# A change to a kernel

A Trainium2 kernel in Tile. Each change is traced through the code before it is run; then its result is given, and at the end why.

## The inputs

From the reference program:

~~~python
kernel_name = 'mk_adaln_attn_ffn_d1_seqx_r4_3b4c06'
~~~

The reference program's inputs, by name, type and shape:

~~~text
x: float32 [32, 64, 1024]
itok_B_0_2: int32 [32]
itok_B_0_7: int32 [32]
L0_cond_W: float32 [1024, 1024]
L0_cond_lora_A: float32 [5, 1024, 32]
L0_cond_lora_B_w: float32 [1024, 32]
L0_attn_w_qkv: float32 [1536, 1024]
L0_attn_b_qkv: float32 [1536]
L0_attn_w_o: float32 [1024, 1024]
L0_attn_b_o: float32 [1024]
L0_cond2_W: float32 [1024, 1024]
L0_cond2_Wr: float32 [8, 1024]
L0_cond2_A: float32 [8, 16, 1024]
L0_cond2_B: float32 [8, 1024, 16]
L0_ffn_W_base: float32 [1024, 1024]
L0_ffn_b_base: float32 [1024]
L0_ffn_W_router: float32 [8, 1024]
L0_ffn_A: float32 [8, 16, 1024]
L0_ffn_B: float32 [8, 1024, 16]
~~~

## The kernel

This version passes the check below.

~~~python
import math
from contextlib import ExitStack
from functools import partial
import numpy as np
import concourse.bacc as bacc
import concourse.bass as bass
import concourse.tile as tile
from concourse import mybir
from concourse._compat import with_exitstack
from concourse.bass_utils import run_bass_kernel_spmd
F32 = mybir.dt.float32
I32 = mybir.dt.int32
AF = mybir.ActivationFunctionType
ALU = mybir.AluOpType
AX = mybir.AxisListType
P = 128
D = 1024
KC = D // P
B, S = 32, 64
T = B * S
HD, NH, NKV = 32, 32, 8
E, R = 8, 16
NL, LR = 5, 32
TH = T // 2
BH = TH // S
NT = TH // P
NS = TH // 512
BS = 512 // S
WG = 256
NQ = D + 2 * NKV * HD
NF = D + E * R + E
SCALE = 1.0 / math.sqrt(HD)
_C = {}
_n = 0
for _name, _w in (
    ("ident", P),
    ("cos", S),
    ("sin", S),
    ("mask", S),
    ("parts", 2 * E),
    ("stack", P),
    ("em8", E),
    ("row", 1),
    ("biases", 10 + 2 * KC),
    ("bv", NKV * HD),
):
    _C[_name] = slice(_n, _n + _w)
    _n += _w
NCONST = _n
def constants():
    c = np.zeros((P, NCONST), np.float32)
    p = np.arange(P)
    c[:, _C["ident"]] = np.eye(P)
    inv = np.float32(1.0) / np.float32(10000.0) ** (np.arange(0, HD, 2, dtype=np.float32) / np.float32(HD))
    ang = np.arange(S, dtype=np.float32)[None, :] * inv.astype(np.float32)[(p % HD) // 2][:, None]
    c[:, _C["cos"]] = np.cos(ang)
    c[:, _C["sin"]] = np.sin(ang) * np.where(p % 2 == 0, -1.0, 1.0)[:, None]
    c[:, _C["mask"]] = np.where(np.arange(S)[None, :] <= (p % S)[:, None], 0.0, -1e20)
    c[:, _C["parts"]] = (p % 32)[:, None] == np.arange(2 * E)[None, :]
    c[:, _C["stack"]] = (p % LR)[:, None] == (p % LR)[None, :]
    c[:, _C["em8"]] = np.arange(E) - E
    c[:, _C["row"]] = p[:, None]
    return c
@with_exitstack
def block_kernel(ctx: ExitStack, tc: tile.TileContext, a, out: bass.AP):
    nc = tc.nc
    PSUM = bass.MemoryType.PSUM
    const = ctx.enter_context(tc.tile_pool(name="const", bufs=1))
    xp = ctx.enter_context(tc.tile_pool(name="xp", bufs=1))
    wp = ctx.enter_context(tc.tile_pool(name="wp", bufs=2))
    scratch = ctx.enter_context(tc.tile_pool(name="scratch", bufs=1, space=bass.MemoryType.DRAM))
    tp = ctx.enter_context(tc.tile_pool(name="tp", bufs=11))
    sm = ctx.enter_context(tc.tile_pool(name="sm", bufs=4))
    psum = ctx.enter_context(tc.tile_pool(name="psum", bufs=5, space=PSUM))
    def ps_tile(name):
        return psum.tile([P, 512], F32, tag="ps", name=name)
    def group_bank(name):
        return psum.tile([P, 512], F32, tag="bank", name=name, bufs=3)
    def tmp(name):
        return tp.tile([P, 512], F32, tag="t", name=name)
    def small(name):
        return sm.tile([P, NT, E], F32, tag="small", name=name, bufs=12)
    cst = const.tile([P, NCONST], F32, tag="consts", name="consts")
    ident, parts = cst[:, _C["ident"]], cst[:, _C["parts"]]
    stack = cst[:, _C["stack"]]
    cos, sin = cst[:, _C["cos"]], cst[:, _C["sin"]]
    mask = cst[:, _C["mask"]]
    em8, row = cst[:, _C["em8"]], cst[:, _C["row"]]
    biases, bv = cst[:, _C["biases"]], cst[:, _C["bv"]]
    index = const.tile([P, B + B // 2], I32, tag="index", name="index")
    def load_x(hf):
        t = [xp.tile([P, TH], F32, tag=f"x{kc}", name=f"x{kc}_{hf}") for kc in range(KC)]
        for kc in range(KC):
            nc.sync.dma_start(t[kc], a["xT"][kc, :, hf * TH : (hf + 1) * TH])
        return t
    in_order = ctx.enter_context(ExitStack())
    in_order.enter_context(
        tc.manual_schedule(
            engines={mybir.EngineType.SP, mybir.EngineType.PE, mybir.EngineType.DVE}
        )
    )
    bqk, bo, bb = biases[:, 0:10], biases[:, 10 : 10 + KC], biases[:, 10 + KC :]
    lab = const.tile([P, B], F32, tag="lab", name="lab")
    wrap = const.tile([P, B], F32, tag="wrap", name="wrap")
    rows_of = const.tile([P, B], I32, tag="rows_of", name="rows_of")
    lang = const.tile([P, B // 2], F32, tag="lang", name="lang")
    lbias = const.tile([P, B // 2, E], F32, tag="lbias", name="lbias")
    def labels_and_languages():
        nc.vector.tensor_copy(lab, index[:, :B])
        nc.vector.tensor_scalar(wrap, lab, 0.0, float(NL), ALU.is_lt, ALU.mult)
        nc.vector.tensor_add(lab, lab, wrap)
        nc.vector.tensor_scalar(lab, lab, 0.0, float(NL - 1), ALU.max, ALU.min)
        nc.vector.tensor_scalar(lab, lab, float(P), row, ALU.mult, ALU.add)
        nc.vector.tensor_copy(rows_of, lab)
        nc.vector.tensor_copy(lang, index[:, B:])
        nc.vector.tensor_scalar(lang, lang, float(E), None, ALU.subtract)
        nc.vector.tensor_tensor(
            lbias,
            em8.unsqueeze(1).to_broadcast([P, B // 2, E]),
            lang.unsqueeze(2).to_broadcast([P, B // 2, E]),
            ALU.is_equal,
        )
        nc.vector.tensor_scalar(lbias, lbias, 5.0, None, ALU.mult)
    H = KC // 2
    def by_sequence(m):
        return m.rearrange("p (b t) -> p b t", t=S)
    def weight_sums(w, name, s=None):
        h = w.shape[1] // 2
        a11, a12 = w[:, :h, :P], w[:, h:, :P]
        a21, a22 = w[:, :h, P:], w[:, h:, P:]
        if s is None:
            s = wp.tile([P, 4, h, P], F32, tag="s", name=f"s_{name}")
        nc.gpsimd.tensor_add(s[:, 0], a21, a22)
        nc.gpsimd.tensor_sub(s[:, 1], s[:, 0], a11)
        nc.gpsimd.tensor_sub(s[:, 2], a11, a21)
        nc.gpsimd.tensor_sub(s[:, 3], a12, s[:, 1])
        return s
    def column_sums(t, b, cols, which=range(4)):
        t1, t2, t3, t4 = (None if x is None else cols(x) for x in t)
        for j in which:
            if j == 0:
                nc.vector.tensor_sub(t1, b(0, 1), b(0, 0))
            elif j == 1:
                nc.vector.tensor_sub(t2, b(1, 1), t1)
            elif j == 2:
                nc.vector.tensor_sub(t3, b(1, 1), b(0, 1))
            else:
                nc.vector.tensor_sub(t4, b(1, 0), t2)
    class Columns:
        def __init__(self, b, n, h, tiles):
            self.b, self.n, self.h, self.tiles = b, n, h, tiles
        def make(self, kc, which=range(4)):
            whole = len(self.b(kc, 0).shape) == 2
            column_sums(
                [t and t[kc] for t in self.tiles],
                lambda i, c: self.b(i * self.h + kc, c),
                lambda t: t[:, : self.n] if whole else by_sequence(t),
                which,
            )
        def __call__(self, j, kc):
            return self.tiles[j][kc][:, : self.n]
    def columns(name, pool, b, n, h=H):
        tiles = [pool.tile([P, h, 512], F32, tag=f"sum{j}", name=f"sum{j}_{name}") for j in range(4)]
        return Columns(b, n, h, [[t[:, kc, :] for kc in range(h)] for t in tiles])
    def all_column_sums(name, pool, b, n):
        t = columns(name, pool, b, n)
        for j in range(4):
            for kc in range(H):
                t.make(kc, (j,))
        return t
    class Group:
        def __init__(self, name, w, s, t, out, extra=None, known=None, bank=group_bank, late=False):
            self.name, self.out, self.extra, self.known, self.late = name, out, extra, known, late
            self.n, self.b, self.new = t.n, t.b, bank
            h = self.h = w.shape[1] // 2
            self.weights = {"11": w[:, :h, :P], "12": w[:, h:, :P], "22": w[:, h:, P:]}
            for j in range(4):
                self.weights[f"s{j + 1}"] = s[:, j]
            self.t = t
        def right(self, x, kc):
            if x[0] == "t":
                return self.t(int(x[1]) - 1, kc)
            return self.b((int(x[0]) - 1) * self.h + kc, int(x[1]) - 1)
        def bank(self, x):
            return self.new(f"{self.name}_{x}")[:, : self.n]
        def sum(self, x):
            return tmp(f"{self.name}_{x}")[:, : self.n]
        tail = None
        def mult(self, ps, left, right, first=False):
            for kc in range(self.h):
                nc.tensor.matmul(
                    ps,
                    self.weights[left][:, kc, :],
                    self.right(right, kc),
                    start=first and kc == 0,
                    stop=kc == self.h - 1,
                    skip_group_check=True,
                )
            if self.tail is not None:
                lhs, rhs = self.tail(left, right)
                nc.tensor.matmul(ps, lhs, rhs, start=False, stop=True, skip_group_check=True)
        def more(self, ps, r, c):
            if self.extra is not None:
                for lhs, rhs in self.extra(r, c):
                    nc.tensor.matmul(ps, lhs, rhs, start=False, stop=True, skip_group_check=True)
        def tell(self, r, c, add):
            if self.known is not None:
                self.known(r, c, add)
        def p1(self):
            self.x, self.add10 = self.bank("x"), self.sum("p1")
            self.mult(self.x, "11", "11", True)
            nc.scalar.copy(self.add10, self.x)
            self.tell(1, 0, self.add10)
        def p6(self):
            self.y, self.add01 = self.bank("y"), self.sum("u1")
            self.mult(self.y, "s2", "t2", True)
            nc.vector.tensor_add(self.add01, self.y, self.add10)
            self.tell(0, 1, self.add01)
        def p5(self):
            self.z = self.bank("z")
            self.mult(self.z, "s1", "t1", True)
            if not self.late:
                self.more(self.z, 1, 1)
        def p7(self):
            self.mult(self.y, "s3", "t3")
            self.add11 = self.sum("u2")
            nc.vector.tensor_add(self.add11, self.y, self.add10)
            self.tell(1, 1, self.add11)
        def out11(self):
            self.out(1, 1, self.z, self.add11)
        def p2(self):
            self.mult(self.x, "12", "21")
            if not self.late:
                self.out00()
        def out00(self):
            self.more(self.x, 0, 0)
            self.out(0, 0, self.x, None)
        def p3(self):
            self.mult(self.z, "s4", "22")
            self.more(self.z, 0, 1)
            self.out(0, 1, self.z, self.add01)
        def p4(self):
            self.mult(self.y, "22", "t4")
            if not self.late:
                self.out10()
        def out10(self):
            self.more(self.y, 1, 0)
            self.out(1, 0, self.y, self.add10)
        MAIN = ("p1", "p6", "p5", "p7", "out11", "p2", "p3", "p4")
        EARLY = ("p1", "p2", "p6", "p5", "p7", "out11", "p4", "p3")
        def main(self):
            for step in self.MAIN:
                getattr(self, step)()
        def early(self):
            for step in self.EARLY:
                getattr(self, step)()
        def without_extra(self):
            for step in (self.p1, self.p6, self.p5, self.p7, self.p2, self.p4):
                step()
        def with_extra(self):
            self.more(self.z, 1, 1)
            self.out11()
            self.out00()
            self.p3()
            self.out10()
    class RankGroup(Group):
        def __init__(self, name, w, s, t, out, rank):
            super().__init__(name, w, s, t, out, late=True)
            self.rank = rank
        def rows(self, ps, r, c, at):
            lhs, rhs = self.rank(r, c, slice(at * LR, (at + 1) * LR))
            nc.tensor.matmul(ps, lhs, rhs, start=False, stop=True, skip_group_check=True)
        def together(self):
            for at, (ps, r, c) in enumerate(((self.x, 0, 0), (self.y, 1, 0), (self.z, 1, 1))):
                self.rows(ps, r, c, at)
            self.out11()
            self.out(0, 0, self.x, None)
        def p4(self):
            self.mult(self.y, "22", "t4")
            self.out(1, 0, self.y, self.add10)
        def p3(self):
            self.mult(self.z, "s4", "22")
            self.rows(self.z, 0, 1, 3)
            self.out(0, 1, self.z, self.add01)
        def main(self, begun=0):
            steps = (self.p1, self.p6, self.p5, self.p7, self.p2, self.together, self.p4, self.p3)
            for step in steps[begun:]:
                step()
    def load_w(from_, name):
        w = wp.tile([P, KC, WG], F32, tag="w", name=f"w_{name}")
        nc.sync.dma_start(w, from_)
        return w
    hp = ctx.enter_context(tc.tile_pool(name="hp", bufs=2))
    def gathered(hf, s, new, n):
        tiles = []
        for b0 in range(0, BS, n):
            t = new(f"a1_{hf}_{s}_{b0}")
            for b in range(n):
                at = hf * BH + s * BS + b0 + b
                nc.gpsimd.indirect_dma_start(
                    t[:, b, :],
                    None,
                    a["a1"],
                    bass.IndirectOffsetOnAxis(ap=rows_of[:, at : at + 1], axis=0),
                )
            tiles.append(t)
        return tiles
    def ranks(hf, s, x, tiles, low):
        n = BS // len(tiles)
        ps = ps_tile(f"h_{hf}_{s}")
        rows = tmp(f"rows_{hf}_{s}")
        def half(i):
            for b in range(BS):
                for g in range(4):
                    kc = i * 4 + g
                    nc.tensor.matmul(
                        ps[g * LR : (g + 1) * LR, b * S : (b + 1) * S],
                        tiles[b // n][:, b % n, kc * LR : (kc + 1) * LR],
                        x[kc][:, (s * BS + b) * S : (s * BS + b + 1) * S],
                        start=(i, b) == (0, 0),
                        stop=i == 1,
                        skip_group_check=True,
                    )
            if i == 1:
                nc.scalar.mul(rows, ps, 0.5)
        def stacked():
            ps = ps_tile(f"low_{hf}_{s}")
            nc.tensor.matmul(ps, stack, rows, start=True, stop=True)
            nc.scalar.copy(low[:, s * 512 : (s + 1) * 512], ps)
        return lambda: half(0), lambda: half(1), stacked
    def new_low(hf):
        return hp.tile([P, TH], F32, tag="hw", name=f"low_{hf}")
    later = []
    def done_later():
        while later:
            later.pop(0)()
    cqkv = scratch.tile([P, KC, NQ], F32, tag="cqkv", name="cqkv")
    cffn = scratch.tile([P, KC, NF], F32, tag="cffn", name="cffn")
    b1q = const.tile([P, NQ], F32, tag="b1q", name="b1q")
    b1d = const.tile([P, 5, P], F32, tag="b1d", name="b1d")
    b2s = scratch.tile([P, NF], F32, tag="b2s", name="b2s")
    wos = scratch.tile([P, 8, 4, 2, P], F32, tag="wos", name="wos")
    def differences(dst, src, n):
        v = src[:, : n * 2 * P].rearrange("p (g r o) -> p g r o", r=2, o=P)
        nc.gpsimd.tensor_sub(dst, v[:, :, 0, :], v[:, :, 1, :])
    with tc.tile_pool(name="gen", bufs=1) as gen:
        def low_rows(name, low, right, n, dst):
            for at in range(0, n, 512):
                m = min(512, n - at)
                ps = ps_tile(f"{name}_{at}")
                for kc in range(KC):
                    nc.tensor.matmul(
                        ps[:, :m], low[:, kc, :], right[:, kc, at : at + m],
                        start=kc == 0, stop=kc == KC - 1,
                    )
                rows = tmp(f"{name}o_{at}")
                nc.scalar.copy(rows[:, :m], ps[:, :m])
                nc.scalar.dma_start(dst[:, at : at + m], rows[:, :m])
        def rank_rows(name, low, right, n, dst):
            banks = {at: ps_tile(f"{name}_{at}") for at in range(0, n, 512)}
            def stacked(at, rows):
                ps = ps_tile(f"{name}s_{at}")
                nc.tensor.matmul(ps, stack, rows, start=True, stop=True)
                nc.scalar.copy(dst[:, at : at + 512], ps)
            def half(i):
                for at, ps in banks.items():
                    for g in range(4):
                        kc = i * H + g
                        nc.tensor.matmul(
                            ps[g * LR : (g + 1) * LR], low[:, kc, :], right[:, kc, at : at + 512],
                            start=i == 0, stop=i == 1,
                        )
                    if i == 1:
                        rows = tmp(f"{name}o_{at}")
                        nc.scalar.copy(rows, ps)
                        later.append(lambda at=at, rows=rows: stacked(at, rows))
            return lambda: half(0), lambda: half(1)
        def halves(right, n):
            return lambda kc, c: right[:, kc, c * n // 2 : (c + 1) * n // 2]
        def sums_of(name, right, n):
            t = Columns(halves(right, n), n // 2, H, [None] * 4)
            def make(*which):
                for j in which:
                    s = gen.tile([P, H, 512], F32, tag=f"sum{j}", name=f"sum{j}_{name}")
                    t.tiles[j] = [s[:, kc, :] for kc in range(H)]
                    for kc in range(H):
                        t.make(kc, (j,))
            return t, make
        def multiply(name, inner, t, n, dst, at, diagonal=False, first=(), order=None, after={}):
            h = n // 2
            ws, groups = list(first), {}
            def load(g):
                while len(ws) <= min(g, 3):
                    ws.append(load_w(a[inner][len(ws)], f"{name}{len(ws)}"))
            def out(g, r, c, ps, add):
                o = tmp(f"{name}{g}{r}{c}")[:, :h]
                if add is None:
                    nc.scalar.copy(o, ps)
                else:
                    nc.vector.tensor_add(o, ps, add)
                if diagonal and r == c:
                    d = o[:, g * P : (g + 1) * P]
                    nc.vector.tensor_add(d, d, ident)
                nc.scalar.dma_start(dst[:, g + r * H, at + c * h : at + (c + 1) * h], o)
            done = list(order) if order is not None else [(0, step) for step in Group.EARLY]
            done += [(g, step) for g in range(done[-1][0] + 1, 4) for step in Group.MAIN]
            for g, step in done:
                if g not in groups:
                    load(g + 1)
                    s = weight_sums(ws[g], f"{name}{g}")
                    groups[g] = Group(f"{name}{g}", ws[g], s, t, partial(out, g))
                getattr(groups[g], step)()
                if (g, step) in after:
                    after[g, step](ws[g])
        wq = gen.tile([P, KC, D], F32, tag="right", name="wq")
        wkv = gen.tile([P, KC, NQ - D], F32, tag="wkv", name="wkv")
        w3 = gen.tile([P, KC, D], F32, tag="right", name="w3")
        w3x = gen.tile([P, KC, NF - D], F32, tag="w3x", name="w3x")
        b1 = gen.tile([P, KC, LR], F32, tag="b1", name="b1")
        w0, w1 = (wp.tile([P, KC, WG], F32, tag="w", name=f"w_cq{g}") for g in range(2))
        first_half, second_half = slice(0, H), slice(H, KC)
        for half in (first_half, second_half):
            nc.sync.dma_start(w0[:, half], a["w1"][0, :, half])
            for kc in range(half.start, half.stop):
                nc.sync.dma_start(wq[:, kc, :], a["wqkv"][:, kc, :D])
                if kc == 0:
                    nc.sync.dma_start(b1, a["b1"])
            nc.sync.dma_start(w1[:, half], a["w1"][1, :, half])
        nc.sync.dma_start(index, a["index"])
        nc.sync.dma_start(cst, a["consts"])
        b1q_rows = rank_rows("b1q", b1, wq, D, b1q)
        t_cq = columns("cq", gen, halves(wq, D), 512)
        for which in ((0, 1), (2, 3)):
            for kc in range(H):
                t_cq.make(kc, which)
        labels_and_languages()
        t_ckv, make_ckv = sums_of("ckv", wkv, NQ - D)
        t_cf, make_cf = sums_of("cf", w3, D)
        first_pass = {}
        def gather_first(s):
            tags = iter(("w_os", "s_os"))
            first_pass[s] = gathered(
                0, s, lambda name: gen.tile([P, 4, KC * LR], F32, tag=next(tags), name=name), 4
            )
        def load_first(w):
            b1q_rows[1]()
            first_pass["x"], first_pass["low"] = load_x(0), new_low(0)
            gather_first(0)
        def first_ranks(s):
            *halves_of_ranks, stacked = ranks(0, s, first_pass["x"], first_pass[s], first_pass["low"])
            for step in halves_of_ranks:
                step()
            later.append(stacked)
            if s == 0:
                gather_first(1)
        def load_kv(w):
            nc.sync.dma_start(wkv, a["wqkv"][:, :, D:])
            done_later()
        multiply(
            "cq", "w1", t_cq, D, cqkv, 0, first=(w0, w1),
            order=[
                *((0, "p1"), (1, "p1"), (0, "p2"), (1, "p2"), (0, "p6"), (0, "p5"), (0, "p7"), (1, "p6")),
                *((0, "out11"), (0, "p4"), (0, "p3"), (1, "p5"), (1, "p7"), (1, "out11"), (1, "p4"), (1, "p3")),
            ],
            after={
                (0, "p1"): lambda w: b1q_rows[0](),
                (0, "p2"): load_first,
                (0, "p6"): lambda w: done_later(),
                (1, "p3"): load_kv,
                (2, "p7"): lambda w: first_ranks(0),
                (2, "p4"): lambda w: done_later(),
                (3, "p7"): lambda w: first_ranks(1),
                (3, "out11"): lambda w: make_ckv(0, 1, 2),
                (3, "p4"): lambda w: done_later(),
            },
        )
        b1kv_rows = rank_rows("b1kv", b1, wkv, NQ - D, b1q[:, D:])
        b1kv_rows[0]()
        make_ckv(3)
        def load_w3(w):
            nc.sync.dma_start(w3, a["w3"][:, :, :D])
            nc.sync.dma_start(w3x, a["w3"][:, :, D:])
        multiply(
            "ckv", "w1", t_ckv, NQ - D, cqkv, D,
            after={
                (0, "p1"): lambda w: b1kv_rows[1](),
                (0, "p7"): lambda w: done_later(),
                (1, "p4"): load_w3,
                (3, "out11"): lambda w: make_cf(0, 1),
            },
        )
        make_cf(2, 3)
        differences(b1d, b1q, 5)
        b2 = gen.tile([P, KC, P], F32, tag="w_os", name="b2")
        nc.sync.dma_start(b2, a["b2"])
        low_rows("b2f0", b2, w3, 512, b2s)
        def narrow(g, w):
            for r in range(2):
                ps = ps_tile(f"cx{g}{r}")
                for kc in range(KC):
                    nc.tensor.matmul(
                        ps[:, : NF - D], w[:, kc, r * P : (r + 1) * P], w3x[:, kc, :],
                        start=kc == 0, stop=kc == KC - 1,
                    )
                o = tmp(f"cx{g}{r}")[:, : NF - D]
                nc.scalar.copy(o, ps[:, : NF - D])
                nc.scalar.dma_start(cffn[:, g + r * H, D:], o)
            for n in range(2 * g, 2 * g + 2):
                wo = gen.tile([P, H, WG], F32, tag="w_os", name=f"w_os{n}")
                nc.sync.dma_start(wo, a["wo"][n % 4, :, n // 4 * H : (n // 4 + 1) * H, :])
                s = gen.tile([P, 4, 2, P], F32, tag="s_os", name=f"s_os{n}")
                weight_sums(wo, None, s)
                nc.gpsimd.dma_start(wos[:, n], s)
        multiply(
            "cf", "w2", t_cf, D, cffn, 0, diagonal=True,
            after={
                (0, "p1"): lambda w: low_rows("b2x", b2, w3x, NF - D, b2s[:, D:]),
                (0, "p7"): lambda w: low_rows("b2f1", b2, w3[:, :, 512:], 512, b2s[:, 512:]),
                (0, "p3"): lambda w: narrow(0, w),
                (1, "p4"): lambda w: narrow(1, w),
                (2, "p4"): lambda w: narrow(2, w),
                (3, "p4"): lambda w: narrow(3, w),
            },
        )
    late = {"logits": const.tile([P, KC, 32], F32, tag="wr", name="wr")}
    nc.sync.dma_start(late["logits"], a["wr2"])
    in_order.close()
    def load_late():
        nc.sync.dma_start(late["logits"][:, :, E : 2 * E], cffn[:, :, NF - E :])
    def gates_of(n, hf, lgv, more):
        nm = f"r{n}_{hf}"
        def wide(v):
            return v.unsqueeze(2).to_broadcast([P, NT, E])
        def one(name):
            return sm.tile([P, NT], F32, tag="one", name=f"{name}{nm}", bufs=10)
        em = em8.unsqueeze(1).to_broadcast([P, NT, E])
        l1 = small(f"l1{nm}")
        nc.vector.tensor_add(l1, lgv, more)
        def first_max(lv, k):
            m = one(f"m{k}")
            nc.vector.tensor_reduce(m, lv, AX.X, ALU.max)
            eq = small(f"eq{k}{nm}")
            nc.vector.tensor_tensor(eq, lv, wide(m), ALU.is_equal)
            nc.vector.tensor_mul(eq, eq, em)
            i = one(f"i{k}")
            nc.vector.tensor_reduce(i, eq, AX.X, ALU.min)
            oh = small(f"oh{k}{nm}")
            nc.vector.tensor_tensor(oh, em, wide(i), ALU.is_equal)
            return m, oh
        m1, oh1 = first_max(l1, 1)
        l2 = small(f"l2{nm}")
        nc.vector.scalar_tensor_tensor(l2, oh1, -3e38, l1, ALU.mult, ALU.add)
        m2, oh2 = first_max(l2, 2)
        e = one("e")
        nc.vector.tensor_sub(e, m2, m1)
        nc.scalar.activation(e, e, AF.Exp)
        g1 = one("g1")
        nc.vector.tensor_scalar(g1, e, 0.5, 0.5, ALU.mult, ALU.add)
        nc.vector.reciprocal(g1, g1)
        g2 = one("g2")
        nc.vector.tensor_mul(g2, g1, e)
        nc.vector.tensor_mul(oh1, oh1, wide(g1))
        nc.vector.tensor_mul(oh2, oh2, wide(g2))
        nc.vector.tensor_add(oh1, oh1, oh2)
        gates = late["pool"].tile([P, NT, E, R], F32, tag="gates", name=f"gates{nm}")
        late["gates"] = nc.gpsimd.tensor_copy(gates, oh1.unsqueeze(3).to_broadcast([P, NT, E, R]))
        return gates
    def scaled(n, hf, h, gates):
        nm = f"r{n}_{hf}"
        both = hp.tile([P, TH], F32, tag="hw", name=f"hw{nm}")
        hw = [both[:, s * 512 : (s + 1) * 512] for s in range(NS)]
        for s in range(NS):
            gp = ps_tile(f"gp{nm}_{s}")
            for i in range(4):
                nc.tensor.transpose(
                    gp[:, i * P : (i + 1) * P],
                    gates[:, s * 4 + i, :, :].rearrange("p e r -> p (e r)"),
                    ident,
                )
            gs = tmp(f"gs{nm}_{s}")
            nc.scalar.copy(gs, gp)
            nc.vector.tensor_mul(hw[s], h[s], gs)
        return hw
    def scoped(name, bufs=1, side="left"):
        return pools.enter_context(tc.tile_pool(name=name, bufs=bufs, side=side, reuse_waits="tile"))
    for hf in range(2):
        x = first_pass["x"] if hf == 0 else load_x(hf)
        def x_half(kc, c, x=x):
            return x[kc].rearrange("p (b c t) -> p b c t", c=2, t=S)[:, :, c, :]
        pools = ExitStack()
        qp = scoped(f"q{hf}")
        act = scoped(f"act{hf}")
        ep = scoped(f"e{hf}", 8)
        attention, pools = pools, ExitStack()
        xt = all_column_sums(f"x{hf}", scoped(f"sums_x{hf}"), x_half, 512)
        q = qp.tile([P, 2, BH, 4, S], F32, tag="q", name=f"q_{hf}")
        if hf == 0:
            low = first_pass["low"]
        else:
            low = new_low(hf)
            a1 = q[:, 1].rearrange("p b m t -> p b (m t)")
            with tc.issue_after(late["gates"].ins):
                tiles = [
                    gathered(hf, s, lambda name: a1[:, s * BS : (s + 1) * BS], BS) for s in range(NS)
                ]
            steps = [ranks(hf, s, x, tiles[s], low) for s in range(NS)]
            first_halves, second_halves, sums = zip(*steps)
        def low_half(c, low=low):
            return low.rearrange("p (b c t) -> p b c t", c=2, t=S)[:, :, c, :]
        k = act.tile([P, 2, BH, S], F32, tag="k", name=f"k_{hf}")
        v = act.tile([P, NT, NKV * HD], F32, tag="v", name=f"v_{hf}")
        def rope(oc, s, raw):
            bs = slice(s, BH, 2)
            dst = q[:, oc // 4, bs, oc % 4, :] if oc < KC else k[:, oc - KC, bs, :]
            c3 = cos.unsqueeze(1).to_broadcast([P, BS, S])
            s3 = sin.unsqueeze(1).to_broadcast([P, BS, S])
            t2 = tmp(f"t2_{hf}_{oc}_{s}")
            rv, t2v = by_sequence(raw), by_sequence(t2)
            nc.vector.stream_shuffle(t2, raw, [i ^ 1 for i in range(32)])
            nc.gpsimd.tensor_mul(rv, rv, c3)
            nc.vector.tensor_mul(t2v, t2v, s3)
            rotated()
            unfinished.append((dst, rv, t2v))
        unfinished = []
        def rotated():
            while unfinished:
                nc.vector.tensor_add(*unfinished.pop())
        def qk_pair(g):
            w = load_w(cqkv[:, :, g * WG : (g + 1) * WG], f"qk{hf}{g}")
            def out(r, c, ps, add):
                oc = 2 * g + r
                raw = tmp(f"raw_{hf}_{oc}_{c}")
                bias = bqk[:, oc : oc + 1]
                if add is None:
                    nc.scalar.activation(raw, ps, AF.Identity, bias=bias)
                else:
                    nc.vector.scalar_tensor_tensor(raw, ps, bias, add, ALU.add, ALU.add)
                rope(oc, c, raw)
            def rank(r, c, rows):
                b = b1d[rows, g, :] if (r, c) == (0, 1) else b1q[rows, (2 * g + r) * P : (2 * g + r + 1) * P]
                return b, low_half(c)[rows]
            return RankGroup(f"qk{hf}{g}", w, weight_sums(w, f"qk{hf}{g}"), xt, out, rank)
        begun = {}
        def v_ranks(*ts):
            for at, t in enumerate(ts):
                begun[t] = group_bank(f"v_{hf}_{t}")[:, :WG]
                rows = slice(at * LR, (at + 1) * LR)
                nc.tensor.matmul(
                    begun[t],
                    low[rows, t * P : (t + 1) * P],
                    b1q[rows, 5 * WG :],
                    start=True,
                    stop=False,
                    skip_group_check=True,
                )
        def v_mult(t):
            for kc in range(KC):
                nc.tensor.matmul(
                    begun[t],
                    x[kc][:, t * P : (t + 1) * P],
                    wv[:, kc, :],
                    start=False,
                    stop=kc == KC - 1,
                    skip_group_check=True,
                )
        def v_out(t):
            nc.vector.tensor_add(v[:, t, :], begun.pop(t), bv)
        def scores(u):
            g, b0 = u // 4, u % 4 * 4
            sc = [ps_tile(f"sc_{hf}_{u}_{j}") for j in range(4)]
            for n in range(8):
                mp, b = n // 4, b0 + n % 4
                for j in range(4):
                    rows = slice(j * HD, (j + 1) * HD)
                    nc.tensor.matmul(
                        sc[j][:, n * S : (n + 1) * S],
                        q[rows, g, b, 2 * mp : 2 * mp + 2, :].rearrange("p m t -> p (m t)"),
                        k[rows, g, b, :],
                        start=True,
                        stop=True,
                    )
            return sc
        units = {}
        def per_key(v):
            return v.rearrange("p (n t) -> p n t", t=S)
        def wide(v):
            return v.unsqueeze(2).to_broadcast([P, 8, S])
        def masked(u, sc=None):
            units[u] = []
            for j, sc in enumerate(sc or scores(u)):
                e = ep.tile([P, 512], F32, tag="e", name=f"e_{hf}_{u}_{j}")
                nc.vector.tensor_add(
                    per_key(e), per_key(sc), mask.unsqueeze(1).to_broadcast([P, 8, S])
                )
                units[u].append(e)
        def maxima(u, js=range(4)):
            for j in js:
                ev = per_key(units[u][j])
                top = sm.tile([P, 8], F32, tag="top", name=f"top_{hf}_{u}_{j}", bufs=6)
                nc.vector.tensor_reduce(top, ev, AX.X, ALU.max)
                nc.gpsimd.tensor_sub(ev, ev, wide(top))
        def normalised(u):
            for e in units[u]:
                nc.scalar.activation(e, e, AF.Exp, scale=SCALE)
            for two in range(2):
                tot = sm.tile([P, 2, 8], F32, tag="tot", name=f"tot_{hf}_{u}_{two}", bufs=4)
                es = [per_key(e) for e in units[u][2 * two : 2 * two + 2]]
                for i in range(2):
                    nc.vector.tensor_reduce(tot[:, i], es[i], AX.X, ALU.add)
                nc.vector.reciprocal(tot, tot)
                for i in range(2):
                    nc.gpsimd.tensor_mul(es[i], es[i], wide(tot[:, i]))
        def turned(u):
            turned = []
            for j, e in enumerate(units.pop(u)):
                pt = ps_tile(f"pt_{hf}_{u}_{j}")
                for n in range(4):
                    nc.tensor.transpose(pt[:, n * P : (n + 1) * P], e[:, n * P : (n + 1) * P], ident)
                ws = wsp.tile([P, 512], F32, tag="ws", name=f"ws_{hf}_{u}_{j}")
                nc.scalar.copy(ws, pt)
                turned.append(ws)
            return turned
        def values(u, turned, bank=ps_tile):
            g, b0 = u // 4, u % 4 * 4
            av = [bank(f"av_{hf}_{u}_{b}") for b in range(2)]
            for i in range(2):
                for j in range(4):
                    for b in range(2):
                        rows, head = slice(b * S, (b + 1) * S), 4 * g + j
                        nc.tensor.matmul(
                            av[b][j * HD : (j + 1) * HD, i * 256 : (i + 1) * 256],
                            v[rows, b0 // 2 + i, head * HD : (head + 1) * HD],
                            turned[j][rows].rearrange("p (m i q) -> p i m q", m=2, i=2)[:, i],
                            start=True,
                            stop=True,
                        )
            for b in range(2):
                nc.scalar.copy(
                    q[:, g, b0 + b : b0 + 4 : 2, :, :],
                    av[b].rearrange("p (i m t) -> p i m t", i=2, t=S),
                )
        pair = qk_pair(4)
        if hf == 0:
            pair.p1()
        else:
            with tc.manual_schedule(engines={mybir.EngineType.PE}):
                for do in first_halves:
                    do()
                pair.p1()
                for do in second_halves + (pair.p6,) + sums:
                    do()
        pair.main(1 + hf)
        for g in (0, 1):
            qk_pair(g).main()
        if hf == 0:
            load_late()
        def o_columns(G):
            return lambda kc, c: q[:, G, c::2, kc, :]
        def o_load(G, p):
            nm = f"o{hf}{G}{p}"
            w = wp.tile([P, 2, H, WG], F32, tag="w", name=f"w_{nm}")
            s = wp.tile([P, 2, 4, 2, P], F32, tag="s", name=f"s_{nm}")
            for i in range(2):
                nc.sync.dma_start(w[:, i], a["wo"][2 * p + i, :, G * H : (G + 1) * H, :])
                nc.sync.dma_start(s[:, i], wos[:, 4 * G + 2 * p + i])
            return w, s
        def o_sums(G, tiles, u0, u1):
            b0, b1 = 2 * (u0 % 4), 2 * (u1 - 1) % 8 + 2
            def b(i, c, kcs):
                return q[:, G, 2 * b0 + c : 2 * b1 : 2, 2 * i + kcs.start : 2 * i + kcs.stop, :]
            for kcs in [slice(0, 2)] if not isinstance(tiles[0], list) else [slice(0, 1), slice(1, 2)]:
                def cols(t):
                    if isinstance(t, list):
                        return by_sequence(t[kcs.start]).unsqueeze(2)[:, b0:b1]
                    return t.rearrange("p k (b t) -> p b k t", t=S)[:, b0:b1]
                column_sums(tiles, lambda i, c: b(i, c, kcs), cols)
        def o_pairs(G, p, ws, t, banks):
            nm = f"o{hf}{G}{p}"
            w, s = ws
            def group(i):
                g = 2 * p + i
                def known(r, c, add):
                    xo = x_half(g + r * H, c)
                    nc.gpsimd.tensor_add(xo, xo, by_sequence(add))
                def out_o(r, c, ps, add):
                    xo = x_half(g + r * H, c)
                    if G == 0:
                        bias = bo[:, g + r * H : g + r * H + 1]
                        nc.vector.scalar_tensor_tensor(xo, by_sequence(ps), bias, xo, ALU.add, ALU.add)
                    else:
                        nc.vector.tensor_add(xo, by_sequence(ps), xo)
                return Group(f"{nm}{i}", w[:, i], s[:, i], t, out_o, None, known, banks[i])
            return [group(i) for i in range(2)]
        with tc.manual_schedule():
            rotated()
            pair = qk_pair(2)
            for u in range(2):
                g = pair
                g.p1()
                g.p6()
                masked(u)
                g.p5()
                maxima(u)
                g.p7()
                g.p2()
                normalised(u)
                g.together()
                if u == 0:
                    pair = qk_pair(3)
                else:
                    wv = load_w(cqkv[:, :, 5 * WG :], f"v{hf}")
                g.p4()
                g.p3()
            v_ranks(0, 1)
            v_mult(0)
            rotated()
            pools.close()
            wsp = scoped(f"ws{hf}", 4)
            sums = scoped(f"sums_o{hf}")
            t0 = [sums.tile([P, 2, 512], F32, tag=f"sum{j}", name=f"sum{j}_o{hf}0") for j in range(4)]
            v_out(0)
            for u in range(4):
                first, second = 2 * u + 1, 2 * u + 2
                ws = turned(u)
                if u > 0:
                    normalised(u + 1)
                v_mult(first)
                v_out(first)
                if 0 < u < 3:
                    o_sums(0, t0, u - 1, u)
                masked(u + 2)
                if u == 3:
                    values(u, ws, group_bank)
                    o_sums(0, t0, u - 1, u + 1)
                    maxima(u + 2)
                    break
                v_ranks(second, second + 1)
                v_mult(second)
                maxima(u + 2)
                v_out(second)
                values(u, ws)
                if u == 0:
                    wo0 = o_load(0, 0)
            wo1 = o_load(0, 1)
            ot = Columns(o_columns(0), 512, 2, [[t[:, kc, :] for kc in range(2)] for t in t0])
            pairs = o_pairs(0, 0, wo0, ot, (group_bank, group_bank))
            pairs += o_pairs(0, 1, wo1, ot, (group_bank, group_bank))
            for u in range(4, 8):
                o = pairs[u - 4]
                ws = turned(u)
                o.p1()
                if 4 < u < 7:
                    normalised(u + 1)
                elif u == 7:
                    t1 = [
                        [ep.tile([P, 512], F32, tag="e", name=f"sumo{hf}{j}{kc}") for kc in range(2)]
                        for j in range(4)
                    ]
                    o_sums(1, t1, 4, 7)
                sc = scores(u + 2) if u < 6 else None
                o.p6()
                if u == 4:
                    normalised(u + 1)
                if u < 6:
                    masked(u + 2, sc)
                o.p5()
                o.p2()
                o.p7()
                if u < 6:
                    maxima(u + 2, range(2))
                if u == 6:
                    wo0 = o_load(1, 0)
                values(u, ws)
                o.out11()
                o.p4()
                if u < 6:
                    maxima(u + 2, range(2, 4))
                o.p3()
            o_sums(1, t1, 7, 8)
            ot = Columns(o_columns(1), 512, 2, t1)
            wo1 = o_load(1, 1)
            pairs = o_pairs(1, 0, wo0, ot, (group_bank, ps_tile))
            pools.close()
            xt = columns(f"y{hf}", scoped(f"sums_y{hf}", side="right"), x_half, 512)
            for p in range(2):
                for step in ("p1", "p6", "p5", "p7", "p2", "out11", "p4", "p3"):
                    for o in pairs:
                        getattr(o, step)()
                    if p == 1 and step in ("p5", "out11"):
                        xt.make(("p5", "out11").index(step))
                pairs = o_pairs(1, 1, wo1, ot, (group_bank, ps_tile))
            attention.close()
        late["pool"] = fp = scoped(f"ffn{hf}", side="right")
        b2f = fp.tile([P, NF], F32, tag="b2f", name=f"b2f_{hf}")
        nc.sync.dma_start(b2f, b2s)
        b3 = fp.tile([P, D], F32, tag="b3", name=f"b3_{hf}")
        nc.sync.dma_start(b3, a["b3"])
        bd = fp.tile([P, 2, P], F32, tag="bd", name=f"bd_{hf}")
        bs = fp.tile([P, 4, 3, P], F32, tag="bs", name=f"bs_{hf}")
        th = fp.tile([P, 4, 512], F32, tag="th", name=f"th_{hf}")
        for kc in range(2, H):
            xt.make(kc)
        lg = ps_tile(f"lg_{hf}")
        for c in range(2):
            rows = ps_tile(f"lgrows_{hf}_{c}")
            for kc in range(KC):
                at = kc % 4 * 32
                nc.tensor.matmul(
                    rows[at : at + 32],
                    late["logits"][:, kc, :],
                    x_half(kc, c),
                    start=(kc < 4),
                    stop=(kc >= 4),
                )
            rs = tmp(f"lgs_{hf}_{c}")
            nc.scalar.copy(rs, rows)
            for i in range(4):
                t = 4 * c + i
                nc.tensor.matmul(
                    lg[:, t * 2 * E : (t + 1) * 2 * E],
                    rs[:, i * P : (i + 1) * P],
                    parts,
                    start=True,
                    stop=True,
                )
        lgv = lg[:, : NT * 2 * E].rearrange("p (t n e) -> p t n e", n=2, e=E)
        lg3 = small(f"lg3_{hf}")
        nc.vector.tensor_copy(lg3, lgv[:, :, 1, :])
        gates2 = gates_of("2", hf, lgv[:, :, 0, :], lbias[:, hf * NT : (hf + 1) * NT, :])
        w = wp.tile([P, KC, WG], F32, tag="w", name=f"w_h{hf}")
        nc.sync.dma_start(w[:, :, :P], a["a2"])
        nc.sync.dma_start(w[:, :, P:], cffn[:, :, D : D + P])
        h = {}
        def out_h(r, c, ps, add):
            h[r, c] = tmp(f"h{hf}{r}{c}")
            if add is None:
                nc.scalar.copy(h[r, c], ps)
            else:
                nc.vector.tensor_add(h[r, c], ps, add)
        Group(f"h{hf}", w, weight_sums(w, f"h{hf}"), xt, out_h).early()
        b2v, b3v = (b[:, :D].rearrange("p (g r o) -> p g r o", r=2, o=P) for b in (b2f, b3))
        for i, b in enumerate((b2v, b3v)):
            nc.gpsimd.tensor_sub(bd[:, i], b[:, 0, 0], b[:, 0, 1])
        nc.gpsimd.tensor_add(bs[:, 0], b2v[:, 1:, 1], b3v[:, 1:, 1])
        nc.gpsimd.tensor_sub(bs[:, 1], bs[:, 0], b2v[:, 1:, 0])
        nc.gpsimd.tensor_sub(bs[:, 2], b2v[:, 1:, 0], b2v[:, 1:, 1])
        nc.gpsimd.tensor_sub(bs[:, 3], b3v[:, 1:, 0], bs[:, 1])
        def ffn_pair(g):
            w = load_w(cffn[:, :, g * WG : (g + 1) * WG], f"f{hf}{g}")
            def out_f(r, c, ps, add):
                oc = 2 * g + r
                o = tmp(f"o_{hf}_{oc}_{c}")
                if add is None:
                    nc.scalar.activation(o, ps, AF.Identity, bias=bb[:, oc : oc + 1])
                else:
                    nc.vector.scalar_tensor_tensor(o, ps, bb[:, oc : oc + 1], add, ALU.add, ALU.add)
                nc.scalar.dma_start(out[oc, :, hf, c, :], o)
            def extra(r, c):
                if (r, c) == (0, 1):
                    return [(bd[:, 0], hw2[1]), (bd[:, 1], hw3[1])]
                return [(b2v[:, 0, r], hw2[c]), (b3v[:, 0, r], hw3[c])]
            def tail(left, right):
                lhs = {"11": b2v[:, g, 0], "12": b3v[:, g, 0], "22": b3v[:, g, 1]}
                rhs = {"11": hw2[0], "21": hw3[0], "22": hw3[1]}
                return (
                    bs[:, int(left[1]) - 1, g - 1] if left[0] == "s" else lhs[left],
                    th[:, int(right[1]) - 1] if right[0] == "t" else rhs[right],
                )
            s = weight_sums(w, f"f{hf}{g}")
            if g == 0:
                return Group(f"f{hf}{g}", w, s, xt, out_f, extra, late=True)
            group = Group(f"f{hf}{g}", w, s, xt, out_f)
            group.tail = tail
            return group
        hw2 = scaled("2", hf, [h[0, c] for c in range(2)], gates2)
        ps = ps_tile(f"lgx_{hf}")
        for t in range(NT):
            nc.tensor.matmul(
                ps[:, t * E : (t + 1) * E],
                hw2[t // 4][:, t % 4 * P : (t % 4 + 1) * P],
                b2f[:, NF - E :],
                start=True,
                stop=True,
            )
        gates3 = gates_of("3", hf, ps[:, : NT * E].rearrange("p (t e) -> p t e", e=E), lg3)
        for c in range(2):
            ps = ps_tile(f"hx_{hf}_{c}")
            nc.tensor.matmul(ps, b2f[:, D : D + P], hw2[c], start=True, stop=True)
            nc.vector.tensor_add(h[1, c], h[1, c], ps)
        first = ffn_pair(0)
        first.without_extra()
        hw3 = scaled("3", hf, [h[1, c] for c in range(2)], gates3)
        first.with_extra()
        column_sums([th[:, j] for j in range(4)], lambda i, c: (hw2, hw3)[i][c], lambda t: t)
        for g in range(1, 4):
            ffn_pair(g).main()
        pools.close()
def _paired(w):
    return w.reshape(KC, P, 2, 4, P).transpose(3, 1, 0, 2, 4).reshape(4, P, KC, 2 * P)
def _chunked(w):
    return w.reshape(KC, P, -1).transpose(1, 0, 2)
def _by_member(w):
    s = w.shape[1:]
    return w.reshape(2, 4, 4, HD, *s).swapaxes(1, 2).reshape(-1, *s)
def kernel(
    x,
    itok_B_0_2,
    itok_B_0_7,
    L0_cond_W,
    L0_cond_lora_A,
    L0_cond_lora_B_w,
    L0_attn_w_qkv,
    L0_attn_b_qkv,
    L0_attn_w_o,
    L0_attn_b_o,
    L0_cond2_W,
    L0_cond2_Wr,
    L0_cond2_A,
    L0_cond2_B,
    L0_ffn_W_base,
    L0_ffn_b_base,
    L0_ffn_W_router,
    L0_ffn_A,
    L0_ffn_B,
):
    n = np.asarray
    wqkv, bqkv = n(L0_attn_w_qkv), n(L0_attn_b_qkv)
    rows = [_by_member(wqkv[:D]), wqkv[D:]]
    bias = np.concatenate([_by_member(bqkv[:D]), bqkv[D : D + 256], n(L0_attn_b_o), n(L0_ffn_b_base)])
    arrays = {
        "consts": np.concatenate(
            [constants()[:, : _C["biases"].start], bias.reshape(-1, P).T, np.tile(bqkv[D + 256 :], (P, 1))], 1
        ),
        "index": np.concatenate(
            [
                np.tile(n(itok_B_0_2), (P, 1)),
                n(itok_B_0_7).reshape(2, 4, 2, 2).transpose(2, 0, 3, 1).reshape(2, B // 2).repeat(S, 0),
            ],
            1,
        ),
        "xT": n(x).reshape(T, D).T.reshape(KC, P, T),
        "w1": _paired(n(L0_cond_W)),
        "a1": n(L0_cond_lora_A).reshape(NL, KC, P, LR).transpose(0, 2, 1, 3).reshape(NL * P, KC * LR),
        "b1": _chunked(n(L0_cond_lora_B_w)),
        "wqkv": _chunked(np.concatenate(rows).T),
        "wo": _paired(_by_member(n(L0_attn_w_o).T)),
        "w2": _paired(n(L0_cond2_W)),
        "wr2": _chunked(np.pad(n(L0_cond2_Wr).T, ((0, 0), (0, 32 - E)))),
        "a2": _chunked(n(L0_cond2_A).reshape(E * R, D).T),
        "b2": _chunked(n(L0_cond2_B).transpose(1, 0, 2).reshape(D, E * R)),
        "w3": _chunked(
            np.concatenate(
                [n(L0_ffn_W_base), n(L0_ffn_A).reshape(E * R, D), n(L0_ffn_W_router)]
            ).T
        ),
        "b3": n(L0_ffn_B).transpose(0, 2, 1).reshape(E * R, D),
    }
    arrays = {f"in_{name}": np.ascontiguousarray(v) for name, v in arrays.items()}
    nc = bacc.Bacc("TRN2", target_bir_lowering=False, num_devices=1)
    aps = {
        name[3:]: nc.dram_tensor(name, v.shape, mybir.dt.from_np(v.dtype), kind="ExternalInput").ap()
        for name, v in arrays.items()
    }
    out = nc.dram_tensor("outT", (KC, P, 2, 2, 512), F32, kind="ExternalOutput").ap()
    with tile.TileContext(nc) as tc:
        block_kernel(tc, aps, out)
    r = run_bass_kernel_spmd(nc, [arrays], core_ids=[0])
    o = n(r.results[0]["outT"]).reshape(D, 2, 2, BS, S)
    return np.ascontiguousarray(o.transpose(1, 3, 2, 4, 0)).reshape(B, S, D)
~~~

## The check

Each version is built for the chip and then run in the instruction-level simulator with its race detector on. The run must end, and the outputs must be finite and agree with the reference within bounds. A version can fail by a data race, a semaphore race, a deadlock, NaN or inf, wrong values, a read of memory that it has not written, or a refusal by the build. The simulator fills memory that was never written with NaN and refuses most reads of bytes that still belong to an earlier tile. Tile gives a tile its slot at its first write; tiles of one tag take their slots in the order in which the code first writes them, while other ready work may be reordered; a deadlock over slots is found when the kernel is built.

## Change 1, to the kernel above

~~~diff
--- before.py
+++ after.py
@@ -430,10 +430,9 @@
         nc.sync.dma_start(cst, a["consts"])
         b1q_rows = rank_rows("b1q", b1, wq, D, b1q)
         t_cq = columns("cq", gen, halves(wq, D), 512)
-        for which in ((0, 1), (2, 3)):
+        for which in ((0, 1), (2,)):
             for kc in range(H):
                 t_cq.make(kc, which)
-        labels_and_languages()
         t_ckv, make_ckv = sums_of("ckv", wkv, NQ - D)
         t_cf, make_cf = sums_of("cf", w3, D)
         first_pass = {}
@@ -453,6 +452,11 @@
             later.append(stacked)
             if s == 0:
                 gather_first(1)
+        def after_first_sum(w):
+            done_later()
+            for kc in range(H):
+                t_cq.make(kc, (3,))
+            labels_and_languages()
         def load_kv(w):
             nc.sync.dma_start(wkv, a["wqkv"][:, :, D:])
             done_later()
@@ -465,7 +469,7 @@
             after={
                 (0, "p1"): lambda w: b1q_rows[0](),
                 (0, "p2"): load_first,
-                (0, "p6"): lambda w: done_later(),
+                (0, "p6"): after_first_sum,
                 (1, "p3"): load_kv,
                 (2, "p7"): lambda w: first_ranks(0),
                 (2, "p4"): lambda w: done_later(),
~~~

### Trace

1. The diff, hunk by hunk.
- Hunk 1: the second pass of `t_cq.make` shrinks from `(2, 3)` to `(2,)`, so the writes of tile `sum3_cq` (pool `gen`, tag `sum3`) leave this place. The call `labels_and_languages()` is removed; it writes `lab`, `wrap`, `rows_of`, `lang`, `lbias`.
- Hunk 2: new `after_first_sum`: `done_later()`, then `t_cq.make(kc, (3,))` for kc 0..3, then `labels_and_languages()`.
- Hunk 3: the hook `(0, "p6")` now calls `after_first_sum`.

2. The traced order of `multiply("cq", ...)`. The hook runs after its step: `getattr(groups[g], step)()` then `after[g, step](ws[g])`. The order begins (0,p1) with hook `b1q_rows[0]`, (1,p1), (0,p2) with hook `load_first`, (1,p2), (0,p6) with hook `after_first_sum`, (0,p5), (0,p7), (1,p6), (0,out11), (0,p4), (0,p3). So `load_first` is traced at step 3 of the list and `after_first_sum` at step 5.

3. The moved sum. For j == 3 `column_sums` does `nc.vector.tensor_sub(t4, b(1, 0), t2)`: it writes `sum3[:, kc, :]`, shape [128, 512] fp32, reading `wq[:, 4 + kc, 0:512]` and `sum1[:, kc, :]`. For kc = 0 it reads `wq[:, 4]`, for kc = 2 `wq[:, 6]`, for kc = 3 `wq[:, 7]`. These are loaded in the `second_half` loop, and `sum1` is written in the `(0, 1)` pass, both earlier in the trace. Operands are unchanged SBUF views starting at partition 0.

4. Is `t4` read before its new write? Its only reader is `p4`: `self.mult(self.y, "22", "t4")`. Before the hook, `p1` reads "11", `p2` reads "21" (both straight from `wq`), and `p6` reads "t2". The first `p4` is (0,p4), tenth in the list, five steps after the hook. Write precedes read.

5. The slot of tag `sum3`. The pool has `bufs=1`. The next tile of the tag is `sum3_ckv`, written in `make_ckv(3)` after the whole `cq` multiply. First writes stay in the order cq, ckv, cf, and the last read of `sum3_cq`, (3,p4), comes before `make_ckv(3)`. No cycle on this tag.

6. Neighbours on VectorE. The four subtractions now follow `nc.vector.tensor_add(self.add01, self.y, self.add10)` of (0,p6), which waits on TensorE matmuls needing `t2` and the GpSimd weight sums, all traced earlier. `done_later()` holds two `stacked` closures, TensorE and ScalarE work, as before. The subtractions need nothing traced later, so no backward wait forms.

7. The moved `labels_and_languages()`. Inputs: `index` and `cst` (`row`, `em8`), loaded by `nc.sync.dma_start(index, a["index"])` and `nc.sync.dma_start(cst, a["consts"])` before the hunk. Outputs: outside the function `lbias` is first read in `gates_of("2", ...)`, long after. `lab`, `wrap`, `lang` are read only inside the function. That leaves `rows_of`, whose single writer is `nc.vector.tensor_copy(rows_of, lab)`.

8. Who reads `rows_of` first? `gathered`: `bass.IndirectOffsetOnAxis(ap=rows_of[:, at : at + 1], axis=0)`. `load_first` ends with `gather_first(0)`, which calls `gathered(0, 0, new, 4)`. With BS = 8 and n = 4: b0 = 0 gives at = 0, 1, 2, 3 into the `w_os` tile, b0 = 4 gives at = 4, 5, 6, 7 into the `s_os` tile. These eight indirect DMAs are traced at (0,p2), two list steps before the writer at (0,p6). In the passing code the writer stood before `multiply`.

9. Does any line write `rows_of` earlier? It is made by `const.tile([P, B], I32, tag="rows_of", name="rows_of")` with no memset and no load. Tile draws dependencies from the access history in trace order. At the eight reads the history holds no write, so no read-after-write wait exists; the removed call took that wait away. The later `tensor_copy` becomes a write after those reads, so any edge drawn runs from gathers to copy. `manual_schedule` lists SP, PE and DVE and adds no earlier writer. The gathers take their offsets from columns 0..7 of a tile that has had no first write.

10. Remaining readers. `gather_first(1)` runs in `first_ranks(0)` at (2,p7), at = 8..15, after the writer. The hf = 1 gathers, at = 16..31, come later still. Both are covered.

11. Could a deadlock come first? If the copy waits on the gathers, the gathers need only GpSimd order and the free `w_os`, `s_os` slots, not later VectorE work. No cycle shows. The printed lines do not show whether the builder rejects a read of a tile without a slot.

12. Weighing. The `t4` move closes at step 4. The read of unwritten `rows_of` at (0,p2) is certain on every schedule. The offset read itself comes before its results: an out-of-range row of `a1` (640 rows, same class of fault), or NaN in `low`. A build refusal or a race report is possible but rests on nothing printed. The forecast is a failure by a read of never-written memory in the first gather.

Verdict before the run: it reads memory that it has not written, or goes out of bounds (chance of passing: 3 in 100).

### Result

The version read memory that it had not written, or went out of bounds.

~~~text
RuntimeError: Attempt to read data for sbuf tensor rows_of_81 (id: 10) accessed memory that's uninitialized
~~~

## Trying a fix

Steps 8 and 9 found it: the message's `rows_of_81` (id: 10) is likely tile `rows_of`, read in `gather_first(0)` before its write. The `labels_and_languages()` call must precede that gather; placing it inside `load_first` still keeps it after the opening matmuls, as the change intended.

~~~diff
--- before.py
+++ after.py
@@ -445,4 +445,5 @@
             b1q_rows[1]()
             first_pass["x"], first_pass["low"] = load_x(0), new_low(0)
+            labels_and_languages()
             gather_first(0)
         def first_ranks(s):
@@ -457,5 +458,4 @@
             for kc in range(H):
                 t_cq.make(kc, (3,))
-            labels_and_languages()
         def load_kv(w):
             nc.sync.dma_start(wkv, a["wqkv"][:, :, D:])
~~~

The copy into `rows_of` is now traced before all gathers, so each waits for it. On VectorE the labels follow sums 0 to 2 and need only `index` and `cst`, whose loads precede the `w2` load that waits for a weight slot. Sum 3 still precedes (0,p4) and needs nothing later. No tile or byte is added. The remaining risk is a slot cycle from the moved sum, and none shows. Chance of passing: 94 in 100.

The patched version passed the check.

The failing and the patched version differ only in where `labels_and_languages()` is called, and both keep the move of `t_cq.make(kc, (3,))`, so the run bears out the write-before-gather order. The patched version was not run on a chip. It cures the fault. "Still keeps it after the opening matmuls" holds only in trace order: no VectorE instruction is traced between sum 2 and the moved call, so the labels regain their place ahead of the (0,p6) add. That part of the change is given up.

## Why change 1 failed

Tile makes a read wait only on writes traced before it, and an indirect DMA's offset operand is such a read. In the passing kernel the same gather lines were protected because `labels_and_languages()` was called ahead of `multiply`.

A chip could be harmed too (not run): stale bytes could pick wrong rows of `a1`, and the Trainium skill's "Debugging Trainium Hangs" says that a DMA that reads an invalid address can abort and never complete.

The trace in hindsight. Steps 8 and 9 decided it. Step 11 left open whether the builder rejects a read of a tile that has no write yet; the message is an uninitialized read, neither a build refusal nor a race report. It also settles that in the simulator the offset read is stopped before any out-of-range row or NaN. The patched version keeps the moved `t_cq.make(kc, (3,))` and passes, which agrees with steps 3 to 6.

To carry over. When a change moves a call that writes a tile to a later point in the trace, list each tile it writes and find every read of it traced between the old place and the new one, following calls nested in hooks. The offset operand of an indirect DMA counts as such a read.
